# A change to a kernel

A Trainium2 kernel in raw Bass. Each change is traced through the code before it is run; then its result is given, and at the end why.

## The inputs

From the reference program:

~~~python
kernel_name = 'mk_seq_postln_d2_jaxref_r4_d9ccb4'
~~~

The reference program's inputs, by name, type and shape:

~~~text
L0_attn_x: float32 [4, 512, 512]
L0_attn_W_qkv: float32 [512, 3072]
L0_attn_W_out: float32 [2048, 512]
L0_attn_s: float32 [1, 8, 4]
L0_ffn_lut: float32 [16]
L0_ffn_gate_idx: int32 [1376, 512]
L0_ffn_up_idx: int32 [1376, 512]
L0_ffn_down_idx: int32 [512, 1376]
L1_attn_W_Q: float32 [32, 512, 64]
L1_attn_W_K: float32 [8, 512, 64]
L1_attn_W_V: float32 [8, 512, 64]
L1_attn_W_O: float32 [8, 64, 512]
L1_ffn_w_gate_up: float32 [4096, 512]
L1_ffn_w_proj: float32 [512, 2048]
~~~

## The kernel

This version passes the check below. Parts that the changes do not touch are left out, as marked.

~~~python
import itertools
from contextlib import ExitStack
import concourse.bass as bass
from concourse import mybir
ALU = mybir.AluOpType
ACT = mybir.ActivationFunctionType
AX = mybir.AxisListType
F32 = mybir.dt.float32
F32R = mybir.dt.float32r
BF16 = mybir.dt.bfloat16
U16 = mybir.dt.uint16
I32 = mybir.dt.int32
P = 128
B, L, D = 4, 512, 512
KT = D // P
QT = L // P
HD = 64
SCALE = HD ** -0.5
NKV = 8
GQ = 4
NPAIR = GQ // 2
GW = (GQ + 2) * HD
# ... lines 23 to 28 left out
TW = 2 * KT * P + D
# ... lines 30 to 40 left out
class Shared:
# ... lines 42 to 46 left out
    def semaphore(self, name):
        ctx, used = self.open[-1]
        used.append(ctx.enter_context(self.nc.semaphore(name)))
        return used[-1]
    def clear_old(self, sp):
        for sem in self.open[0][1]:
# ... lines 53 to 55 left out
def stand(s, engine):
    engine.sem_inc(s.stood, 1)
def mm3(nc, out, w, x, first=True, last=True, on_last=None):
    ins = None
    n = len(w)
    for i in range(n):
        (wh, wl), (xh, xl) = w[i], x[i]
        nc.tensor.matmul(out, wh, xh, start=first and i == 0, stop=False)
# ... lines 64 to 111 stand in the diff
COLS = {"q0": 0, "kv": P, "q1": 2 * P}
WFIRST = 2 * P
CANDS = LUT // 2
SEL = CANDS - 1
CAND_ORDER = (4, 5, 6, 7, 0, 1, 2, 3)
SWAP16 = [(j + 16) % 32 for j in range(32)]
def head_of(s, lag):
    return (s - lag) // 2
def first_attention(s, xT_hi, xT_lo):
    nc = s.nc
    with ExitStack() as ctx:
        sb = lambda name, shape, dt=F32: ctx.enter_context(nc.sbuf_tensor(name, shape, dt))
        sem = lambda name: s.semaphore(name)
        raw = sb("b_raw", [P, KT * GW])
        wq = [sb(f"b_wq_{n}", [P, KT, GW], F32R) for n in ("hi", "lo")]
        wo = [sb(f"b_wo_{n}", [P, NPAIR, D], F32R) for n in ("hi", "lo")]
        qs = sb("b_qs", [P, GQ, L], F32R)
# ... lines 129 to 131 left out
        rope_x = sb("b_rope_x", [P, L])
# ... lines 133 to 135 left out
        cos = sb("b_cos", [P, L])
        sin = sb("b_sin", [P, L])
        window = sb("b_window", [P, 2 * P], BF16)
        ident_bf = sb("b_ident_bf", [P, P], BF16)
        probs = sb("b_probs", [P, 2, QT, L])
        pT = [sb(f"b_pT_{n}", [P, 2, L], F32R) for n in ("hi", "lo")]
        o32 = sb("b_o32", [P, L])
        o = [sb(f"b_o_{n}", [P, NPAIR, L], F32R) for n in ("hi", "lo")]
# ... lines 144 to 155 left out
        idx = sb("b_idx", [P, LC], I32)
        bit0 = sb("b_bit0", [P, 2, LC], U16)
        bit = {i: sb(f"b_bit{i}", [P, LC], U16) for i in (1, 2, 3)}
        wsel = sb("b_wsel", [P, LC])
# ... lines 160 to 165 stand in the diff
        raw_hi = sem("b_raw_hi")
        raw_lo = sem("b_raw_lo")
        rope_m = sem("b_rope_m")
        rope_in = sem("b_rope_in")
        rope_sh = sem("b_rope_sh")
        rope_cos = sem("b_rope_cos")
        rope_sin = sem("b_rope_sin")
        rope_r = sem("b_rope_r")
        rope_hi = sem("b_rope_hi")
        rope_lo = sem("b_rope_lo")
        stacked = sem("b_stacked")
        v_m = sem("b_v_m")
        v_hi = sem("b_v_hi")
        v_done = sem("b_v_done")
# ... lines 180 to 189 left out
        t_ready = sem("b_t_ready")
# ... lines 191 to 196 left out
        o_norm = sem("b_o_norm")
        o_hi = sem("b_o_hi")
        o_lo = sem("b_o_lo")
        out_m = sem("b_out_m")
# ... lines 201 to 206 left out
        sel_done = sem("b_sel_done")
        w_stored = sem("b_w_stored")
        block = ctx.enter_context(nc.Block())
# ... lines 210 to 215 stand in the diff
                sp.wait_ge(rope_lo, block_index + 1)
                for to, of in zip(dst, srcs):
                    sp.dma_start(to.bitcast(F32), of.bitcast(F32)).then_inc(stacked, 16)
            def stack_queries(block_index, pair):
                lo, hi = slice(0, HD), slice(HD, P)
                stack(block_index,
                      (qs[lo, 2 * pair, :], qs[hi, 2 * pair, :], qs[lo, 2 * pair + 1, :], qs[hi, 2 * pair + 1, :]),
                      (rope_h[lo, :], rope_l[lo, :], rope_h[hi, :], rope_l[hi, :]))
            def stack_keys(block_index, par):
                lo, hi = slice(0, HD), slice(HD, P)
                stack(block_index, (kh[lo, par, :], kh[hi, par, :], kl[lo, par, :], kl[hi, par, :]),
                      (rope_h[lo, :], rope_h[lo, :], rope_l[lo, :], rope_l[lo, :]))
            def unit(g, b, before, this):
# ... lines 229 to 235 left out
                if b == 0:
                    sp.wait_ge(raw_lo, 3 * g + 1)
                    stand(s, sp)
                    sp.dma_start(raw_o, s.wout_d[g]).then_inc(raw_in, 16)
# ... lines 240 to 243 left out
                if b == 1:
                    sp.wait_ge(raw_lo, 3 * g + 2)
                    stand(s, sp)
                    sp.dma_start(raw_w, s.wqkv_d[g + 1]).then_inc(raw_in, 16)
                if before:
                    sp.wait_ge(s_ready, STEPS * u)
                    stand(s, sp)
                stack_keys(NBLOCK * u + 3, (b + 1) % 2)
                sp.wait_ge(bit_done, 3 * u + 3)
                stand(s, sp)
                sp.dma_start(idx[:], s.idx_d[u + 1]).then_inc(idx_in, 16)
# ... lines 255 to 269 stand in the diff
                for b in range(B):
                    unit(g, b, True, True)
            unit(NKV, 0, True, False)
            sp.wait_ge(w_stored, 16 * LUT_CHUNKS)
            sp.wait_ge(stacked, 64 * (NBLOCK * UNITS + 2))
# ... lines 275 to 280 stand in the diff
                products = [(wq[a][:, i, cols], x[:, i, tok]) for i in range(KT)
                            for a, x in ((0, xT_hi), (0, xT_lo), (1, xT_hi))]
                for i in range(first, last):
                    ins = nc.tensor.matmul(s.M[:], *products[i], start=i == 0, stop=i == len(products) - 1)
                if last == len(products):
                    ins.then_inc(rope_m, 1)
            def transpose_v():
                for t in range(QT):
                    last = nc.tensor.transpose(s.M[:, HD * t:HD * (t + 1)],
                                               rope_x[HD:P, P * t:P * (t + 1)], s.ident[HD:P, HD:P])
                last.then_inc(v_m, 1)
# ... lines 292 to 296 left out
            def project_out(t, bank):
                tok = slice(P * t, P * (t + 1))
                mm3(nc, bank, [(o[0][:, p, tok], o[1][:, p, tok]) for p in range(NPAIR)],
                    [(wo[0][:, p, :], wo[1][:, p, :]) for p in range(NPAIR)]).then_inc(out_m, 1)
            def early_turn(g, b, st, before, this):
                u = B * g + b
                if st == 0 and this:
                    if before:
# ... lines 305 to 312 stand in the diff
                    if b == B - 1:
                        pe.wait_ge(raw_lo, 3 * g + 3)
                    project("kv", b + 1, 0, 4)
                if st == 2 and this:
                    project("kv", b + 1, 8, 12)
                if st == 3 and before:
                    if this:
                        pe.wait_ge(rope_in, NBLOCK * u + 4)
                    else:
                        pe.wait_ge(o_norm, 2 * u - 1)
# ... lines 323 to 332 stand in the diff
                    t = {6: 1, 7: 3}[st]
                    project_out(t, s.M[:] if this else s.S[:, t, :])
            def late_turn(g, b, st, before, this):
                u = B * g + b
                if st == 0 and this:
# ... lines 338 to 352 stand in the diff
                    if b == 1:
                        pe.wait_ge(raw_lo, 3 * g + 2)
                    pe.wait_ge(o_lo, 2 * u)
                    project_out(0, s.M[:] if this else s.S[:, 0, :])
                if st == 6 and before:
                    if this:
                        pe.wait_ge(x_added, QT * (u - 1) + 2)
                    project_out(2, s.M[:] if this else s.S[:, 2, :])
                if st == 7 and this:
                    if before:
                        pe.wait_ge(x_added, QT * u)
                    else:
                        pe.wait_ge(rope_in, 5)
                    pe.wait_ge(spread_done, 2 * u + 1)
                    transpose_spread()
            def scores(g, b, st, before):
# ... lines 369 to 371 left out
                if st == 0:
                    pe.wait_ge(stacked, 64 * (NBLOCK * u + 2))
                if st == 4:
                    pe.wait_ge(stacked, 64 * (NBLOCK * u + 3))
# ... lines 376 to 378 left out
                tiles = [2 * c + i for i in range(2)]
# ... lines 380 to 382 left out
                for bank, t in zip(banks, tiles):
                    lo = max(0, t - 1) * P
# ... lines 385 to 390 left out
            def transposes(g, b, st, before):
# ... lines 392 to 395 left out
                for i in range(2):
# ... lines 397 to 402 left out
                    last.then_inc(t_ready, 1)
            def values(g, b, st, before):
# ... lines 405 to 407 left out
                if c == 0:
                    if head == 0:
                        pe.wait_ge(v_done, u + 1)
# ... lines 411 to 420 left out
            def unit(g, b, before, this):
                for st in range(STEPS):
# ... lines 423 to 425 left out
                    early_turn(g, b, st, before, this)
                    if this:
                        scores(g, b, st, before)
# ... lines 429 to 441 stand in the diff
                for b in range(B):
                    unit(g, b, True, True)
            unit(NKV, 0, True, False)
        @block.gpsimd
        def _(pool):
            def rotate(r, rows):
                pool.wait_ge(rope_sh, r + 1)
                nc.gpsimd.tensor_tensor(rope_x[rows, :], rope_x[rows, :], cos[rows, :], ALU.mult).then_inc(rope_cos, 1)
                nc.gpsimd.tensor_tensor(rope_s[rows, :], rope_s[rows, :], sin[rows, :], ALU.mult).then_inc(rope_sin, 1)
                pool.wait_ge(rope_cos, r + 1)
                pool.wait_ge(rope_sin, r + 1)
                nc.gpsimd.tensor_tensor(rope_x[rows, :], rope_x[rows, :], rope_s[rows, :], ALU.add).then_inc(rope_r, 1)
            def rope_rest(r, rows):
                pool.wait_ge(rope_hi, r + 1)
                nc.gpsimd.tensor_tensor(rope_l[rows, :], rope_x[rows, :], rope_h[rows, :].bitcast(F32),
                                        ALU.subtract).then_inc(rope_lo, 1)
            def denominators(pair, p):
# ... lines 459 to 463 left out
                nc.gpsimd.tensor_tensor(den[:], rs[:, two, :], es[:, two, :], ALU.add).then_inc(den_sum, 1)
            def spread_out(pair):
                pool.wait_ge(den_done, pair + 1)
                if not isinstance(pair, int) or pair > 0:
                    pool.wait_ge(rb_m, pair)
                stand(s, pool)
                nc.gpsimd.tensor_copy(spread[:], rden[:].rearrange("p h t -> p t h").unsqueeze(3)
                                      .to_broadcast([P, QT, 2, HD])).then_inc(spread_done, 1)
            def o_rest(pair, p):
                pool.wait_ge(o_hi, pair + 1)
                nc.gpsimd.tensor_tensor(o[1][:, p, :], o32[:], o[0][:, p, :].bitcast(F32),
                                        ALU.subtract).then_inc(o_lo, 1)
# ... lines 476 to 484 left out
            def put_candidate(b, i):
                j = CAND_ORDER[i]
                out = (four, odd, two, odd, wsel, odd, two, odd)[i]
                nc.gpsimd.tensor_scalar(out[:], bit0[:, b % 2, :], lut_step[:, j:j + 1], lut[:, 2 * j:2 * j + 1],
                                        ALU.mult, ALU.add).then_inc(cand_done, 1)
            def weight_rest(count, part, whi, wlo):
                pool.wait_ge(raw_hi, count)
                nc.gpsimd.tensor_tensor(wlo, part, whi.bitcast(F32), ALU.subtract).then_inc(raw_lo, 1)
            def unit(g, b, before, this):
                u = B * g + b
                full, half = slice(0, P), slice(0, HD)
                for st in range(STEPS):
# ... lines 497 to 499 left out
                        denominators(2 * u - 1, 1)
                    if st == 1 and this:
                        rotate(NBLOCK * u + 2, full)
# ... lines 503 to 515 stand in the diff
                        rotate(NBLOCK * u + 3, half)
                        candidate(u, 3)
                        put_candidate(b, 3)
                        rope_rest(NBLOCK * u + 3, half)
# ... lines 520 to 525 left out
                    if st == 5 and this:
# ... lines 527 to 529 left out
                        spread_out(2 * u)
                        rotate(NBLOCK * u + 4, full)
                    if st == 6 and this:
                        rope_rest(NBLOCK * u + 4, full)
                        candidate(u, 6)
                        put_candidate(b, 6)
                        if b == 2:
                            weight_rest(3 * g + 3, raw_w[:, :, W_FIRST], wq[0][:, :, W_FIRST], wq[1][:, :, W_FIRST])
# ... lines 538 to 549 stand in the diff
            for g in range(1, NKV):
                for b in range(B):
                    unit(g, b, True, True)
            unit(NKV, 0, True, False)
        @block.scalar
        def _(act):
            def rope_evacuate(r, v_read):
                act.wait_ge(rope_m, r + 1)
                if not isinstance(r, int) or r > 0:
                    act.wait_ge(rope_lo, r)
                if v_read is not None:
                    act.wait_ge(v_m, v_read)
                nc.scalar.copy(rope_x[:], s.M[:]).then_inc(rope_in, 1)
            def rope_split(r, rows):
                act.wait_ge(rope_r, r + 1)
                if not isinstance(r, int) or r > 0:
                    act.wait_ge(stacked, 64 * r)
                nc.scalar.copy(rope_h[rows, :], rope_x[rows, :]).then_inc(rope_hi, 1)
            def low_half(g, b, st):
# ... lines 569 to 573 left out
                nc.scalar.copy(o32[HD * (head % 2):HD * (head % 2 + 1), :], s.O[HD:P, :]).then_inc(o_low, 1)
            def low_half_first(g, b, st):
                act.wait_ge(av_done, head_of(st, 5) + 1)
                nc.scalar.copy(o32[HD * (head_of(st, 5) % 2):HD * (head_of(st, 5) % 2 + 1), :],
                               s.O[HD:P, :]).then_inc(o_low, 1)
# ... lines 579 to 607 left out
            def o_split(pair, p):
                act.wait_ge(o_norm, pair + 1)
                nc.scalar.copy(o[0][:, p, :], o32[:]).then_inc(o_hi, 1)
            def weight_split(count, part, whi):
                act.wait_ge(raw_in, 16 * count)
                nc.scalar.copy(whi, part).then_inc(raw_hi, 1)
            def unit(g, b, before, this):
                u = B * g + b
                full, half = slice(0, P), slice(0, HD)
                for st in range(STEPS):
# ... lines 618 to 625 left out
                    if this if st >= 3 else before:
                        j = STEPS * u + st - 3
                        for i in range(2):
                            act.wait_ge(t_ready, 2 * j + 1 + i)
                            nc.scalar.copy(pT[0][:, i, :], s.T[:, i, :]).then_inc(t_hi, 1)
# ... lines 631 to 642 left out
                    if st == 0:
                        rope_evacuate(NBLOCK * u + 2, None)
                    if st == 1:
                        rope_split(NBLOCK * u + 2, full)
                    if st == 3:
# ... lines 648 to 656 stand in the diff
                        weight_split(2 * g + 3, raw_w[:, :, W_FIRST], wq[0][:, :, W_FIRST])
# ... lines 658 to 671 stand in the diff
                for b in range(B):
                    unit(g, b, True, True)
            unit(NKV, 0, True, False)
        @block.vector
        def _(dve):
            word = idx[:].bitcast(U16).rearrange("p (n two) -> p n two", two=2)[:, :, 0]
            def take_bit0(u, b):
                dve.wait_ge(idx_in, 16 * (u + 1))
                stand(s, dve)
# ... lines 681 to 695 left out
            def maximum(g, b, st):
                n = STEPS * (B * g + b) + st
                dve.wait_ge(s_ready, n + 1)
                nc.vector.reduce_max(mx[:, st % 2, :], s.S[:, 2 * (st % 2):2 * (st % 2) + 2, :], AX.X).then_inc(mx_done, 1)
# ... lines 700 to 705 left out
            def add_halves(g, b, st):
# ... lines 707 to 709 left out
                nc.vector.tensor_tensor(o32[rows, :], s.O[0:HD, :], o32[rows, :], ALU.add).then_inc(o_add, 1)
            def normalise(pair):
                dve.wait_ge(rb_m, pair + 1)
                dve.wait_ge(o_add, 2 * pair + 2)
                nc.vector.tensor_tensor(o32[:], o32[:], s.M[:], ALU.mult).then_inc(o_norm, 1)
            def add_output(u, b, t, bank):
                dve.wait_ge(out_m, QT * u + t + 1)
                xt = s.x[:, QT * (b % B) + t, :]
                nc.vector.tensor_tensor(xt, xt, bank, ALU.add).then_inc(x_added, 1)
            def rope_swap(r, rows):
                dve.wait_ge(rope_in, r + 1)
                stand(s, dve)
                nc.vector.stream_shuffle(rope_s[rows, :], rope_x[rows, :], SWAP16).then_inc(rope_sh, 1)
            def v_split(v_index, par):
                dve.wait_ge(v_m, v_index + 1)
                mv = s.M[:, 0:QT * HD].rearrange("p (t d) -> p t d", t=QT)
                nc.vector.tensor_copy(v[:, par, :, 0:HD], mv).then_inc(v_hi, 1)
                dve.wait_ge(v_hi, v_index + 1)
                nc.vector.tensor_tensor(v[:, par, :, HD:P], mv, v[:, par, :, 0:HD].bitcast(F32),
                                        ALU.subtract).then_inc(v_done, 1)
            def unit(g, b, before, this):
                u = B * g + b
                full, half = slice(0, P), slice(0, HD)
# ... lines 733 to 738 stand in the diff
                            nc.vector.tensor_tensor(pT[1][:, i, :], s.T[:, i, :], pT[0][:, i, :].bitcast(F32),
                                                    ALU.subtract).then_inc(t_lo, 1)
                    if st == 3 and before:
                        normalise(2 * u - 1)
                    if st in (6, 7) and before:
                        t = {6: 1, 7: 3}[st]
                        add_output(u - 1, b - 1, t, s.M[:] if this else s.S[:, t, :])
                    if this:
                        maximum(g, b, st)
                    if st == 0 and b == 0 and this:
                        if before:
                            dve.wait_ge(nm_ready, STEPS * u)
                            stand(s, dve)
                        nc.vector.tensor_scalar(nsink_g[:], sink[:, bass.ds(GQ * g, GQ)], -1.0, None,
                                                ALU.mult).then_inc(sink_done, 1)
                    if st == 1 and before:
# ... lines 755 to 762 stand in the diff
                        add_output(u - 1, b - 1, 2, s.M[:] if this else s.S[:, 2, :])
                    if st == 7 and this:
                        normalise(2 * u)
                    if st == 0 and before:
                        select(u - 1, 6)
                    if st == 0 and this:
                        rope_swap(NBLOCK * u + 2, full)
# ... lines 770 to 783 left out
                    if st == 5:
                        rope_swap(NBLOCK * u + 4, full)
                        select(u, 3)
                    if st == 6:
                        select(u, 4)
# ... lines 789 to 800 stand in the diff
            for g in range(1, NKV):
                for b in range(B):
                    unit(g, b, True, True)
            unit(NKV, 0, True, False)
class Norm:
    def __init__(self, nc, ctx, name, keeps=True, semaphore=None):
        self.keeps = keeps
        sb = lambda n, shape, dt=F32: ctx.enter_context(nc.sbuf_tensor(f"{name}n_{n}", shape, dt))
        semaphore = semaphore or (lambda n: ctx.enter_context(nc.semaphore(n)))
        sem = lambda n: semaphore(f"{name}n_{n}")
# ... lines 811 to 822 left out
        self.t_ready = sem("t_ready")
        self.t_hi = sem("t_hi")
        self.t_lo = sem("t_lo")
def norm_stats(s, n, x_of, b, dve, half=None):
    nc = s.nc
    tiles = range(QT) if half is None else range(QT // 2 * half, QT // 2 * (half + 1))
# ... lines 829 to 834 left out
    if half != 0:
        dve.wait_ge(n.mv_done, QT * b + QT)
        nc.vector.tensor_scalar(n.var[:], n.mv[:, :, 1], EPS, None, ALU.add).then_inc(n.var_done, 1)
def norm_apply(s, n, x_of, xn, b, dve, half=None):
# ... lines 839 to 843 left out
    for t in range(QT) if half is None else range(QT // 2 * half, QT // 2 * (half + 1)):
        nc.vector.tensor_scalar(xn[:, t, :], x_of(t), n.mv[:, t, 0:1], n.rstd[:, t:t + 1],
                                ALU.subtract, ALU.mult).then_inc(n.xn_done, 1)
# ... lines 847 to 866 left out
def transpose_tensor(s, n, xn, b, pe, tiles=range(KT)):
    nc = s.nc
    pe.wait_ge(n.xn_done, QT * b + QT)
    for kt in tiles:
# ... lines 871 to 876 left out
    for kt in range(KT):
        act.wait_ge(n.t_ready, KT * b + kt + 1)
        s.nc.scalar.copy(xT[0][:, kt, :], s.T[:, kt % 2, :]).then_inc(n.t_hi, 1)
def transpose_vector(s, n, xT, b, dve, tiles=range(KT)):
    for kt in tiles:
# ... lines 882 to 893 left out
WQ_PIECES = 8
WQ_COLS = KT * D // WQ_PIECES
def first_ffn(s, whi, wlo, wq_sum):
    nc = s.nc
    w32 = s.w32_d.rearrange("p c n -> p (c n)")
    with ExitStack() as ctx:
        sb = lambda name, shape, dt=F32: ctx.enter_context(nc.sbuf_tensor(name, shape, dt))
        sem = lambda name: s.semaphore(name)
        n = Norm(nc, ctx, "d", keeps=False, semaphore=sem)
        wq_part = sb("d_wq_part", [P, WQ_COLS])
        xT = [sb(f"d_xT_{m}", [P, KT, L], F32R) for m in ("hi", "lo")]
        silu = sb("d_silu", [P, L])
        h = [sb(f"d_h_{m}", [P, 2, L], F32R) for m in ("hi", "lo")]
# ... lines 907 to 935 left out
        block = ctx.enter_context(nc.Block())
# ... lines 937 to 943 left out
        def _(sp):
# ... lines 945 to 955 left out
            def load_wq(i):
                g, part = divmod(i, WQ_PIECES)
                cols = slice(WQ_COLS * part, WQ_COLS * (part + 1))
# ... lines 959 to 981 left out
        def _(pe):
            def batch(b, after):
                def project(out, base, it):
                    w = width(it)
                    cols = [TW * it + (base * KT + kt) * w for kt in range(KT)]
                    return mm3(nc, out, [(whi[:, c:c + w], wlo[:, c:c + w]) for c in cols],
                               [(xT[0][:, kt, :], xT[1][:, kt, :]) for kt in range(KT)])
# ... lines 989 to 1032 left out
        def _(pool):
            def weight_rest(it):
                cols = weights_of(it)
                pool.wait_ge(w_hi, it + 1)
                nc.gpsimd.tensor_tensor(wlo[:, cols], wlo[:, cols].bitcast(F32), whi[:, cols].bitcast(F32),
                                        ALU.subtract).then_inc(w_lo, 1)
            weight_rest(0)
            weight_rest(1)
            for it in range(2, IT):
                weight_rest(it)
            pool.wait_ge(wq_in, 16)
            for i in range(WQ_PIECES * (GQ - 1)):
                cols = slice(WQ_COLS * (i % WQ_PIECES), WQ_COLS * (i % WQ_PIECES + 1))
                pool.wait_ge(wq_part_in, 16 * (i + 1))
                if i >= WQ_PIECES:
                    pool.wait_ge(wq_added, i)
                nc.gpsimd.tensor_tensor(wq_sum[:, cols], wq_sum[:, cols], wq_part[:], ALU.add).then_inc(wq_added, 1)
        @block.scalar
        def _(act):
            def weight_split(it):
                cols = weights_of(it)
# ... lines 1054 to 1087 left out
        def _(dve):
# ... lines 1089 to 1158 left out
    b, st = divmod(n, E_STEPS)
# ... lines 1160 to 1166 left out
    b, st = divmod(n, E_STEPS)
# ... lines 1168 to 1171 left out
def second_attention(s, w, pool_of_rows):
    nc = s.nc
    with ExitStack() as ctx:
        sb = lambda name, shape, dt=F32: ctx.enter_context(nc.sbuf_tensor(name, shape, dt))
        sem = lambda name: s.semaphore(name)
        n_ = Norm(nc, ctx, "e", keeps=False, semaphore=sem)
        xT = [sb(f"e_xT_{m}", [P, KT, L], F32R) for m in ("hi", "lo")]
# ... lines 1179 to 1181 left out
        hi = sb("e_hi", [P, L], F32R)
        lo = sb("e_lo", [P, L], F32R)
        qs = sb("e_qs", [P, 2, 2, L], F32R)
# ... lines 1185 to 1187 left out
        probs = sb("e_probs", [P, 2, QT, L])
        pT = [sb(f"e_pT_{m}", [P, 2, L], F32R) for m in ("hi", "lo")]
        o = [sb(f"e_o_{m}", [P, E_SLOTS, L], F32R) for m in ("hi", "lo")]
# ... lines 1191 to 1206 left out
        stacked = sem("e_stacked")
# ... lines 1208 to 1211 left out
        v_done = sem("e_v_done")
# ... lines 1213 to 1219 left out
        t_ready = sem("e_t_ready")
# ... lines 1221 to 1226 left out
        o_norm = sem("e_o_norm")
        o_hi = sem("e_o_hi")
        o_lo = sem("e_o_lo")
        out_m = sem("e_out_m")
        x_added = sem("e_x_added")
        block = ctx.enter_context(nc.Block())
        LOW, HIGH = slice(0, HD), slice(HD, P)
        @block.sync
        def _(sp):
# ... lines 1236 to 1248 left out
            for g in range(B * E_PAIRS):
                to = qs[:, g % 2]
# ... lines 1251 to 1260 left out
        def _(pe):
            freed = []
            def project(name, g, first, last, bank):
                b, j = divmod(g, E_PAIRS)
                i = "qkv".index(name)
                cols = slice(P * j, P * (j + 1))
                if first == 0:
                    pe.wait_ge(n_.t_lo, KT * (b + 1))
                    if freed:
                        pe.wait_ge(*freed.pop())
                products = [(w[a][:, i, kt, cols], xT[x][:, kt, :]) for kt in range(KT) for a, x in ((0, 0), (0, 1), (1, 0))]
                for p in range(first, last):
                    ins = nc.tensor.matmul(bank, *products[p], start=p == 0, stop=p == len(products) - 1)
                if last == len(products):
                    if name == "v":
                        ins.then_inc(vT_ready, 1)
                        freed.append((vT_in, g + 1))
                    else:
                        ins.then_inc(m_ready, 1)
                        freed.append((m_in, 2 * g + "qk".index(name) + 1))
            def turn_x(b, kt):
                pe.wait_ge(n_.xn_done, QT * (b + 1))
                pe.wait_ge(*freed.pop())
                for t in range(QT):
                    last = nc.tensor.transpose(s.M[:, P * t:P * (t + 1)], s.x[:, QT * b + t, P * kt:P * (kt + 1)],
                                               s.ident[:])
                last.then_inc(n_.t_ready, 1)
                freed.append((n_.t_lo, KT * b + kt + 1))
# ... lines 1289 to 1311 left out
            def scores(n):
# ... lines 1313 to 1320 left out
                tiles = [(s.S[:, 2 * c + i, :], 2 * c + i) for i in range(2)]
# ... lines 1322 to 1401 left out
        def _(pool):
# ... lines 1403 to 1405 left out
            def spread_out(g):
                pool.wait_ge(rden_done, g + 1)
                if g > 0:
                    pool.wait_ge(rb_m, g)
                nc.gpsimd.tensor_copy(spread[:], rden[:].rearrange("p h t -> p t h").unsqueeze(3)
                                      .to_broadcast([P, QT, 2, HD])).then_inc(spread_done, 1)
# ... lines 1412 to 1429 left out
        def _(act):
# ... lines 1431 to 1446 left out
            def turned_high(b, kt, bank):
                act.wait_ge(n_.t_ready, KT * b + kt + 1)
                nc.scalar.copy(xT[0][:, kt, :], bank).then_inc(n_.t_hi, 1)
# ... lines 1450 to 1516 left out
        def _(dve):
# ... lines 1518 to 1520 left out
            def turned_low(b, kt, bank):
                dve.wait_ge(n_.t_hi, KT * b + kt + 1)
                nc.vector.tensor_tensor(xT[1][:, kt, :], bank, xT[0][:, kt, :].bitcast(F32),
                                        ALU.subtract).then_inc(n_.t_lo, 1)
            def v_split(g):
                mv = s.M[:].rearrange("p (t h d) -> p t h d", t=QT, h=2)
                dve.wait_ge(v_m, g + 1)
                if g >= 2:
                    dve.wait_ge(av_done, 2 * (g - 1))
                nc.vector.tensor_copy(v[:, g % 2, :, :, 0:HD], mv).then_inc(v_hi, 1)
                dve.wait_ge(v_hi, g + 1)
                nc.vector.tensor_tensor(v[:, g % 2, :, :, HD:P], mv, v[:, g % 2, :, :, 0:HD].bitcast(F32),
                                        ALU.subtract).then_inc(v_done, 1)
            def maximum(n):
# ... lines 1535 to 1539 left out
                cols = slice(0, L) if c else slice(0, 3 * P)
# ... lines 1541 to 1546 left out
            def add_halves(head):
                rows = slice(HD * (head % 2), HD * (head % 2 + 1))
                of = o32[rows, head // 2 % 2, :]
                dve.wait_ge(o_low, head + 1)
                nc.vector.tensor_tensor(of, s.O[0:HD, :], of, ALU.add).then_inc(o_add, 1)
            def normalise(g):
                of = o32[:, g % 2, :]
# ... lines 1554 to 1566 left out
            def weight_rest(i):
                dve.wait_ge(w_hi, i + 1)
                nc.vector.tensor_tensor(w[1][:, i], probs[:, (i - 1) % 2], w[0][:, i].bitcast(F32),
                                        ALU.subtract).then_inc(w_lo[i], 1)
# ... lines 1571 to 1611 left out
def last_ffn(s, w):
    nc = s.nc
    with ExitStack() as ctx:
        sb = lambda name, shape, dt=F32: ctx.enter_context(nc.sbuf_tensor(name, shape, dt))
        sem = lambda name: ctx.enter_context(nc.semaphore(name))
# ... lines 1617 to 1620 left out
        xT = [sb(f"f_xT_{m}", [P, KT, L], F32R) for m in ("hi", "lo")]
        silu = sb("f_silu", [P, L])
        h32 = sb("f_h32", [P, 2, L])
        h = [sb(f"f_h_{m}", [P, 2, L], F32R) for m in ("hi", "lo")]
# ... lines 1625 to 1649 left out
        block = ctx.enter_context(nc.Block())
        @block.sync
        def _(sp):
            for it in range(HT):
                if it == 2:
                    s.clear_old(sp)
                if it >= 2:
                    sp.wait_ge(widened, it - 1)
                per = TC // QP
                sp.dma_start(raw[:, it % 2, :].rearrange("p (q n) -> p q n", q=per),
                             s.wq_d[per * it:per * (it + 1)].rearrange("q p n -> p q n")).then_inc(raw_in[it % 2], 16)
            with sp.Fori(0, B) as b:
                sp.wait_ge(n2.xn_done, QT * b + QT)
                sp.dma_start(s.out_d[b].rearrange("(t p) d -> p t d", p=P), y[:]).then_inc(stored, 16)
            sp.wait_ge(stored, 16 * B)
        @block.tensor
        def _(pe):
            def batch(b, after):
                def project(out, col):
                    for kt in range(KT):
                        lhs = w[:, col + P * kt:col + P * (kt + 1)]
                        nc.tensor.matmul(out, lhs, xT[0][:, kt, :], start=kt == 0, stop=False)
                        last = nc.tensor.matmul(out, lhs, xT[1][:, kt, :], start=False, stop=kt == KT - 1)
                    return last
# ... lines 1674 to 1711 left out
        def _(pool):
            def batch(b, after):
                pool.wait_ge(sums_ready, b)
                for it in range(HT):
                    pool.wait_ge(h_done, HT * b + it + 1)
                    pool.wait_ge(squares_done, HT * b + it)
                    out = squares if it == 0 else square
                    ins = nc.gpsimd.tensor_tensor(out[:], h32[:, it % 2, :], h32[:, it % 2, :], ALU.mult)
                    ins.then_inc(squared, 1)
                    pool.wait_ge(squared, HT * b + it + 1)
                    if it == 0:
                        pool.sem_inc(squares_done, 1)
                    else:
                        nc.gpsimd.tensor_tensor(squares[:], squares[:], square[:], ALU.add).then_inc(squares_done, 1)
                    if after and it == NORM_IT + 4:
                        norm_keep(s, n, xn, b + 1, pool)
            norm_keep(s, n, xn, 0, pool)
            with pool.Fori(0, B - 1) as b:
                batch(b, True)
            batch(B - 1, False)
        @block.scalar
        def _(act):
# ... lines 1734 to 1763 left out
        def _(dve):
            nc.vector.memset(ones[:], 1.0).then_inc(ones_done, 1)
            def batch(b, before, after):
# ... lines 1767 to 1782 left out
                nc.vector.tensor_scalar(ms[:], s.M[:, 0:2 * QT].rearrange("p (t o) -> p t o", o=2)[:, :, 0],
                                        1.0 / HID, RMS_EPS, ALU.mult, ALU.add).then_inc(ms_done, 1)
# ... lines 1785 to 1790 left out
                for t in range(QT):
                    nc.vector.scalar_tensor_tensor(y[:, t, :], s.S[:, t, :], rrms[:, t:t + 1], s.x[:, QT * b + t, :],
                                                   ALU.mult, ALU.add).then_inc(x_added, 1)
# ... lines 1794 to 1801 left out
def build(nc, a, out):
    with ExitStack() as ctx:
        s = Shared(nc)
        s.out_d = out
        s.x_d, s.wqkv_d, s.wout_d, s.sink_d = a["x"], a["wqkv"], a["wout"], a["sink"]
        s.lut_d, s.idx_d, s.wt_d = a["lut"], a["idx"], a["w_ternary"]
        s.w_q_d, s.w_k_d, s.w_v_d, s.w_o_d = a["w_q"], a["w_k"], a["w_v"], a["w_o"]
        s.cos_d, s.sin_d, s.ident_d, s.window_d = a["cos"], a["sin"], a["ident"], a["window"]
        s.causal_d, s.blocks_d = a["causal"], a["blocks"]
        s.w32_d = nc.dram_tensor("w32", [P, LUT_CHUNKS, LC], F32).ap()
        s.wq_d = nc.dram_tensor("wq", [Q_PIECES, P, QP], BF16).ap()
        s.stood = ctx.enter_context(nc.semaphore("stood"))
        s.S = ctx.enter_context(nc.psum_tensor("S", [P, QT, L], F32))
        s.T = ctx.enter_context(nc.psum_tensor("T", [P, 2, L], F32))
        s.O = ctx.enter_context(nc.psum_tensor("O", [P, L], F32))
        s.M = ctx.enter_context(nc.psum_tensor("M", [P, L], F32))
        s.x = ctx.enter_context(nc.sbuf_tensor("x", [P, B * QT, D], F32))
        s.ident = ctx.enter_context(nc.sbuf_tensor("ident", [P, P], F32))
        with ExitStack() as c:
# ... lines 1821 to 1827 stand in the diff
            with ExitStack() as c:
                whi, wlo = (c.enter_context(nc.sbuf_tensor(f"ffn_{n}", [P, LUT_COLS], F32R)) for n in ("hi", "lo"))
                s.begin()
                first_ffn(s, whi, wlo, wq_sum)
                s.drop_old()
            with ExitStack() as c:
                w = [c.enter_context(nc.sbuf_tensor(f"w2_{n}", [P, 4, KT, D], F32R)) for n in ("hi", "lo")]
# ... lines 1835 to 1840 left out
def _lay_out(i):
# ... lines 1842 to 1846 left out
    for g in range(NKV):
        q = [heads[:, GQ * g + h, turn] for h in range(GQ)]
        kv = [heads[:, GQ * NKV + g, turn], heads[:, (GQ + 1) * NKV + g, :]]
        cols = q[0:2] + kv + q[2:4]
# ... lines 1851 to 1858 left out
    for it in range(IT):
# ... lines 1860 to 1867 left out
    tiles = lambda m: m.reshape(KT, P, -1).transpose(1, 0, 2)
    wq = i["L1_attn_W_Q"].reshape(NKV, GQ, D, HD).transpose(1, 2, 0, 3).reshape(GQ, D, NKV * HD)
    a["w_q"] = np.stack([tiles(m) for m in wq])
    for name, of in (("w_k", "L1_attn_W_K"), ("w_v", "L1_attn_W_V")):
# ... lines 1872 to 1901 left out
~~~

## The check

Each version is built for the chip and then run in the instruction-level simulator with its race detector on. The run must end, and the outputs must be finite and agree with the reference within bounds. A version can fail by a data race, a semaphore race, a deadlock, NaN or inf, wrong values, a read of memory that it has not written, or a refusal by the build. The simulator fills memory that was never written with NaN and refuses most reads of bytes that still belong to an earlier tile.

## Change 1, to the kernel above

~~~diff
--- before.py
+++ after.py
@@ -64,48 +64,6 @@
         nc.tensor.matmul(out, wh, xl, start=False, stop=False)
         ins = nc.tensor.matmul(out, wl, xh, start=False, stop=last and i == n - 1)
     return ins
-def load_and_transpose(s, xT_hi, xT_lo):
-    nc = s.nc
-    with ExitStack() as ctx:
-        sem = lambda name: s.semaphore(name)
-        x_in = [sem(f"a_x_in{b}") for b in range(B)]
-        ident_in = sem("a_ident_in")
-        t_ready = sem("a_t_ready")
-        hi_done = sem("a_hi_done")
-        lo_done = sem("a_lo_done")
-        block = ctx.enter_context(nc.Block())
-        @block.sync
-        def _(sp):
-            sp.dma_start(s.ident[:], s.ident_d).then_inc(ident_in, 16)
-            for b in range(B):
-                sp.dma_start(s.x[:, QT * b:QT * (b + 1), :],
-                             s.x_d[b].rearrange("(t p) d -> p t d", p=P)).then_inc(x_in[b], 16)
-        @block.tensor
-        def _(pe):
-            pe.wait_ge(ident_in, 16)
-            for b in range(B):
-                pe.wait_ge(x_in[b], 16)
-                for kt in range(KT):
-                    n = b * KT + kt
-                    if n >= 2:
-                        pe.wait_ge(lo_done, n - 1)
-                    for t in range(QT):
-                        last = nc.tensor.transpose(s.T[:, n % 2, P * t:P * (t + 1)],
-                                                   s.x[:, QT * b + t, P * kt:P * (kt + 1)], s.ident[:])
-                    last.then_inc(t_ready, 1)
-        @block.scalar
-        def _(act):
-            for n in range(B * KT):
-                act.wait_ge(t_ready, n + 1)
-                nc.scalar.copy(xT_hi[:, n % KT, L * (n // KT):L * (n // KT + 1)],
-                               s.T[:, n % 2, :]).then_inc(hi_done, 1)
-        @block.vector
-        def _(dve):
-            for n in range(B * KT):
-                cols = slice(L * (n // KT), L * (n // KT + 1))
-                dve.wait_ge(hi_done, n + 1)
-                nc.vector.tensor_tensor(xT_lo[:, n % KT, cols], s.T[:, n % 2, :],
-                                        xT_hi[:, n % KT, cols].bitcast(F32), ALU.subtract).then_inc(lo_done, 1)
 STEPS = 2 * GQ
 UNITS = B * NKV
 NBLOCK = 3
@@ -160,6 +118,16 @@
         odd = sb("b_odd", [P, LC])
         two = sb("b_two", [P, LC])
         four = sb("b_four", [P, LC])
+        x_in = [sem(f"b_x_in{b}") for b in range(B)]
+        ident_in = sem("b_ident_in")
+        xt_ready = sem("b_xt_ready")
+        xt_hi = sem("b_xt_hi")
+        xt_lo = sem("b_xt_lo")
+        first_cos = sem("b_first_cos")
+        first_sin = sem("b_first_sin")
+        first_r = sem("b_first_r")
+        first_hi = sem("b_first_hi")
+        first_lo = sem("b_first_lo")
         const_in = sem("b_const_in")
         window_cast = sem("b_window_cast")
         raw_in = sem("b_raw_in")
@@ -210,6 +178,10 @@
         raw_w = raw[:].rearrange("p (k n) -> p k n", k=KT)
         raw_o = raw[:, 0:NPAIR * D].rearrange("p (k n) -> p k n", k=NPAIR)
         W_FIRST, W_REST = slice(0, WFIRST), slice(WFIRST, GW)
+        first_x, first_s = probs[:, 0, 0, :], probs[:, 0, 1, :]
+        first_h, first_l = pT[0][:, 0, :], pT[1][:, 0, :]
+        turn_banks = [s.T[:, 0, :], s.T[:, 1, :], s.S[:, 1, :], s.S[:, 2, :], s.S[:, 3, :]]
+        nturn = len(turn_banks)
         @block.sync
         def _(sp):
             def stack(block_index, dst, srcs):
@@ -255,15 +227,26 @@
                 sp.wait_ge(s_ready, STEPS * u + STEPS // 2)
                 stand(s, sp)
                 stack_queries(NBLOCK * u + 4, 0)
+            def load_x(b):
+                sp.dma_start(s.x[:, QT * b:QT * (b + 1), :],
+                             s.x_d[b].rearrange("(t p) d -> p t d", p=P)).then_inc(x_in[b], 16)
+            sp.dma_start(s.ident[:], s.ident_d).then_inc(ident_in, 16)
+            load_x(0)
             sp.dma_start(raw_w, s.wqkv_d[0]).then_inc(raw_in, 16)
+            sp.dma_start(rope_x[:, 0:2 * P], s.window_d).then_inc(const_in, 16)
             sp.dma_start(cos[:], s.cos_d).then_inc(const_in, 16)
             sp.dma_start(sin[:], s.sin_d).then_inc(const_in, 16)
             sp.dma_start(sink[:], s.sink_d).then_inc(const_in, 16)
             sp.dma_start(lut[:], s.lut_d).then_inc(const_in, 16)
-            sp.dma_start(rope_x[:, 0:2 * P], s.window_d).then_inc(const_in, 16)
+            for b in range(1, B):
+                load_x(b)
             sp.dma_start(idx[:], s.idx_d[0]).then_inc(idx_in, 16)
             stack_keys(0, 0)
-            stack_queries(1, 0)
+            lo, hi = slice(0, HD), slice(HD, P)
+            sp.wait_ge(first_lo, 1)
+            for to, of in ((qs[lo, 0, :], first_h[lo, :]), (qs[hi, 0, :], first_l[lo, :]),
+                           (qs[lo, 1, :], first_h[hi, :]), (qs[hi, 1, :], first_l[hi, :])):
+                sp.dma_start(to.bitcast(F32), of.bitcast(F32)).then_inc(stacked, 16)
             for b in range(B):
                 unit(0, b, b > 0, True)
             for g in range(1, NKV):
@@ -275,6 +258,21 @@
             sp.wait_ge(raw_in, 16 * (2 * NKV + 1))
         @block.tensor
         def _(pe):
+            def turn_x(b, tiles=range(KT)):
+                if tiles[0] == 0:
+                    pe.wait_ge(x_in[b], 16)
+                for kt in tiles:
+                    n = KT * b + kt
+                    if n >= nturn:
+                        pe.wait_ge(xt_lo, n - nturn + 1)
+                    for t in range(QT):
+                        last = nc.tensor.transpose(turn_banks[n % nturn][:, P * t:P * (t + 1)],
+                                                   s.x[:, QT * b + t, P * kt:P * (kt + 1)], s.ident[:])
+                    last.then_inc(xt_ready, 1)
+            def project_first():
+                cols = slice(COLS["q0"], COLS["q0"] + P)
+                return mm3(nc, s.S[:, 0, :], [(wq[0][:, i, cols], wq[1][:, i, cols]) for i in range(KT)],
+                           [(xT_hi[:, i, 0:L], xT_lo[:, i, 0:L]) for i in range(KT)])
             def project(name, b, first, last):
                 cols = slice(COLS[name], COLS[name] + P)
                 tok = slice(L * (b % B), L * (b % B + 1))
@@ -305,8 +303,6 @@
                         pe.wait_ge(o_norm, 2 * u - 1)
                     if b == 0 and before:
                         pe.wait_ge(raw_lo, 3 * g + 1)
-                    if not before:
-                        pe.wait_ge(rope_in, 2)
                     project("q1", b, 0, 6)
                 if st == 1 and this:
                     pe.wait_ge(rope_in, NBLOCK * u + 3)
@@ -323,10 +319,14 @@
                     pe.wait_ge(spread_done, 2 * u)
                     transpose_spread()
                 if st == 4 and this:
-                    pe.wait_ge(v_done, u + 2)
-                    project("q0", b + 1, 0, 4)
+                    if before:
+                        pe.wait_ge(o_norm, 2 * u)
+                    else:
+                        pe.wait_ge(rope_in, NBLOCK * u + 4)
+                    stand(s, pe)
+                    transpose_v()
                 if st == 5 and this:
-                    project("q0", b + 1, 8, 12)
+                    project("q0", b + 1, 6, 12)
                 if st in (6, 7) and before:
                     if this:
                         pe.wait_ge(x_added, QT * (u - 1) + (1 if st == 6 else 3))
@@ -338,15 +338,9 @@
                     project("q1", b, 6, 12)
                 if st == 1 and this:
                     project("kv", b + 1, 4, 8)
-                if st == 3 and this:
-                    if before:
-                        pe.wait_ge(o_norm, 2 * u)
-                    else:
-                        pe.wait_ge(rope_in, NBLOCK * u + 4)
-                    stand(s, pe)
-                    transpose_v()
                 if st == 4 and this:
-                    project("q0", b + 1, 4, 8)
+                    pe.wait_ge(v_done, u + 2)
+                    project("q0", b + 1, 0, 6)
                 if st == 5 and before:
                     if this:
                         pe.wait_ge(rope_in, NBLOCK * u + 5)
@@ -429,13 +423,20 @@
                     late_turn(g, b, st, before, this)
                     if late:
                         values(g, b, st, before)
-            pe.wait_ge(window_cast, 2)
+            pe.wait_ge(ident_in, 16)
+            turn_x(0)
             pe.wait_ge(raw_lo, 1)
+            pe.wait_ge(xt_lo, KT)
             project("kv", 0, 0, 12)
+            project_first().then_inc(rope_m, 1)
+            turn_x(1)
             pe.wait_ge(rope_in, 1)
             transpose_v()
+            for b in range(2, B):
+                turn_x(b)
+            pe.wait_ge(window_cast, 2)
             pe.wait_ge(v_done, 1)
-            project("q0", 0, 0, 12)
+            pe.wait_ge(xt_lo, KT * B)
             for b in range(B):
                 unit(0, b, b > 0, True)
             for g in range(1, NKV):
@@ -503,13 +504,12 @@
                         candidate(u, 0)
                         put_candidate(b, 0)
                         rope_rest(NBLOCK * u + 2, full)
+                    if st == 1 and before:
+                        spread_out(2 * u - 1)
+                    if st == 1 and this:
                         for i in (1, 2):
                             candidate(u, i)
                             put_candidate(b, i)
-                        if b == 1:
-                            weight_rest(3 * g + 2, raw_o, wo[0][:], wo[1][:])
-                    if st == 2 and before:
-                        spread_out(2 * u - 1)
                     if st == 2 and this and b == B - 1:
                         weight_rest(3 * g + 4, raw_w[:, :, W_REST], wq[0][:, :, W_REST], wq[1][:, :, W_REST])
                     if st == 3 and this:
@@ -538,12 +538,15 @@
                     if st == 7 and this:
                         candidate(u, 7)
                         put_candidate(b, 7)
+                        if b == 0:
+                            weight_rest(3 * g + 2, raw_o, wo[0][:], wo[1][:])
+            weight_rest(1, raw_w, wq[0][:], wq[1][:])
             pool.wait_ge(const_in, 16 * 5)
-            weight_rest(1, raw_w, wq[0][:], wq[1][:])
             rotate(0, slice(0, HD))
             rope_rest(0, slice(0, HD))
-            rotate(1, slice(0, P))
-            rope_rest(1, slice(0, P))
+            pool.wait_ge(rope_lo, 1)
+            for count in (rope_cos, rope_sin, rope_r, rope_lo):
+                pool.sem_inc(count, 1)
             pool.wait_ge(lut_diff, 1)
             for b in range(B):
                 unit(0, b, b > 0, True)
@@ -648,9 +651,9 @@
                         rope_split(NBLOCK * u + 3, half)
                     if st == 6:
                         rope_split(NBLOCK * u + 4, full)
-                    if st == 0 and b == 1:
+                    if st == 7 and b == 0:
                         if before:
-                            act.wait_ge(out_m, QT * (u - 1))
+                            act.wait_ge(out_m, QT * u)
                         weight_split(2 * g + 2, raw_o, wo[0][:])
                     if st == 5 and b == 2:
                         act.wait_ge(rope_m, NBLOCK * u + 5)
@@ -658,14 +661,29 @@
                     if st == 1 and b == B - 1:
                         act.wait_ge(rope_m, NBLOCK * u + 3)
                         weight_split(2 * g + 3, raw_w[:, :, W_REST], wq[0][:, :, W_REST])
+            def turned_high(b, tiles=range(KT)):
+                for kt in tiles:
+                    n = KT * b + kt
+                    act.wait_ge(xt_ready, n + 1)
+                    nc.scalar.copy(xT_hi[:, kt, L * b:L * (b + 1)], turn_banks[n % nturn]).then_inc(xt_hi, 1)
+            turned_high(0, (0, 1))
             weight_split(1, raw_w, wq[0][:])
+            turned_high(0, (2, 3))
             act.wait_ge(const_in, 16 * 5)
             nc.scalar.copy(window[:], rope_x[:, 0:2 * P]).then_inc(window_cast, 1)
             nc.scalar.copy(ident_bf[:], s.ident[:]).then_inc(window_cast, 1)
+            act.wait_ge(window_cast, 2)
             rope_evacuate(0, None)
+            act.wait_ge(rope_m, 2)
+            nc.scalar.copy(first_x, s.S[:, 0, :]).then_inc(rope_in, 1)
+            turned_high(1)
             rope_split(0, slice(0, HD))
-            rope_evacuate(1, 1)
-            rope_split(1, slice(0, P))
+            act.wait_ge(rope_hi, 1)
+            act.sem_inc(rope_hi, 1)
+            act.wait_ge(first_r, 1)
+            nc.scalar.copy(first_h, first_x).then_inc(first_hi, 1)
+            for b in range(2, B):
+                turned_high(b)
             for b in range(B):
                 unit(0, b, b > 0, True)
             for g in range(1, NKV):
@@ -733,6 +751,8 @@
                 for st in range(STEPS):
                     if st % 2 and (this if st >= 5 else before):
                         add_halves(g, b, st)
+                    if st == 4 and this:
+                        v_split(u + 1, (b + 1) % 2)
                     if this if st >= 3 else before:
                         for i in range(2):
                             dve.wait_ge(t_hi, 2 * (STEPS * u + st - 3) + 1 + i)
@@ -755,8 +775,6 @@
                         reciprocals(2 * u - 1)
                     if st == 5 and this:
                         reciprocals(2 * u)
-                    if st == 3 and this:
-                        v_split(u + 1, (b + 1) % 2)
                     if st == 5 and before:
                         add_output(u - 1, b - 1, 0, s.M[:] if this else s.S[:, 0, :])
                     if st == 6 and before:
@@ -789,12 +807,33 @@
                     if st == 7:
                         select(u, 5)
                         take_bit0(u + 1, b + 1)
+            def turned_low(b, tiles=range(KT)):
+                for kt in tiles:
+                    n = KT * b + kt
+                    cols = slice(L * b, L * (b + 1))
+                    dve.wait_ge(xt_hi, n + 1)
+                    nc.vector.tensor_tensor(xT_lo[:, kt, cols], turn_banks[n % nturn], xT_hi[:, kt, cols].bitcast(F32),
+                                            ALU.subtract).then_inc(xt_lo, 1)
+            turned_low(0)
+            rope_swap(0, slice(0, HD))
+            dve.wait_ge(rope_in, 2)
             dve.wait_ge(const_in, 16 * 5)
+            stand(s, dve)
+            nc.vector.stream_shuffle(first_s, first_x, SWAP16).then_inc(rope_sh, 1)
+            nc.vector.tensor_tensor(first_x, first_x, cos[:], ALU.mult).then_inc(first_cos, 1)
+            dve.wait_ge(rope_sh, 2)
+            nc.vector.tensor_tensor(first_s, first_s, sin[:], ALU.mult).then_inc(first_sin, 1)
+            dve.wait_ge(first_cos, 1)
+            dve.wait_ge(first_sin, 1)
+            nc.vector.tensor_tensor(first_x, first_x, first_s, ALU.add).then_inc(first_r, 1)
+            turned_low(1)
+            v_split(0, 0)
+            dve.wait_ge(first_hi, 1)
+            nc.vector.tensor_tensor(first_l, first_x, first_h.bitcast(F32), ALU.subtract).then_inc(first_lo, 1)
+            for b in range(2, B):
+                turned_low(b)
             pairs = lut[:].rearrange("p (j two) -> p j two", two=2)
             nc.vector.tensor_tensor(lut_step[:], pairs[:, :, 1], pairs[:, :, 0], ALU.subtract).then_inc(lut_diff, 1)
-            rope_swap(0, slice(0, HD))
-            v_split(0, 0)
-            rope_swap(1, slice(0, P))
             take_bit0(0, 0)
             for b in range(B):
                 unit(0, b, b > 0, True)
@@ -1821,7 +1860,6 @@
             xT_hi = c.enter_context(nc.sbuf_tensor("xT_hi", [P, KT, B * L], F32R))
             xT_lo = c.enter_context(nc.sbuf_tensor("xT_lo", [P, KT, B * L], F32R))
             s.begin()
-            load_and_transpose(s, xT_hi, xT_lo)
             first_attention(s, xT_hi, xT_lo)
         with ExitStack() as kept:
             wq_sum = kept.enter_context(nc.sbuf_tensor("wq_sum", [P, KT * D], F32))
~~~

### Trace

1. Hunks, in order.
- `load_and_transpose` and its Block and eight semaphores go.
- Thirteen semaphores are added: `x_in`, `ident_in`, `xt_*`, `first_*`.
- Aliases: `first_x`, `first_s` on `probs[:, 0, 0/1]`; `first_h`, `first_l` on `pT[0/1][:, 0]`; five `turn_banks` (T0, T1, S1, S2, S3).
- SP: x and ident loads move in; block 1 is stacked from `first_h`/`first_l`.
- PE: `turn_x`, `project_first` (bank S0). `transpose_v` moves from late st 3 to early st 4. q0 is split 0-6 and 6-12 instead of three parts.
- Pool: `spread_out(2u-1)` moves from st 2 to st 1; `raw_o` rest moves from b=1 st 1 to b=0 st 7. Block 1 becomes four `sem_inc`.
- ScalarE: `raw_o` split moves to b=0 st 7; new prologue.
- VectorE: `v_split` moves from st 3 to the head of st 4; new prologue.

2. Turn banks. `if n >= nturn: pe.wait_ge(xt_lo, n - nturn + 1)`. n=0..3 take T0, T1, S1, S2 and n=4 takes S3, all without a wait. n=5 reuses T0 and needs `xt_lo` 1, which is low half 0. n=9 needs 5, n=15 (T0, after n=10) needs 11. Each low half follows its `xt_hi`, so both readers are finished. Five 2 KiB banks plus S0 and M are distinct, so PE writes meet no reader in the same bank.

3. Does the prologue deadlock?
- PE: n=0..3, `raw_lo` 1, `xt_lo` 4, kv (`rope_m` 1), first (`rope_m` 2), n=4..7 (needs at most `xt_lo` 3), `rope_in` 1, `transpose_v`, n=8..15, `window_cast` 2, `v_done` 1, `xt_lo` 16.
- ScalarE: high 0,1; `raw_in` 16; high 2,3; `const_in` 80; casts; `rope_m` 1; `rope_m` 2; high 4..7; `rope_r` 1; `first_r` 1; high 8..15.
- VectorE: low 0..3; `rope_in` 1; `rope_in` 2; first rotation; low 4..7; `v_m` 1; `first_hi` 1; low 8..15.
- Pool: `raw_hi` 1, constants, `rope_sh` 1, `rope_hi` 1, `rope_lo` 1, increments.
PE n=8 needs `xt_lo` 4, already met; n=9 needs 5, from low 4, which of PE's turns needs none after n=4. `rope_r` 1 comes from Pool with no wait on block 1. No cycle.

4. Can the window data in `rope_x` be overwritten early? The DMA fills `rope_x[:, 0:2 * P]`; the cast reads it, then `act.wait_ge(window_cast, 2)` precedes `rope_evacuate(0, None)`. The five DMAs on `const_in` are window, cos, sin, sink, lut, matching `16 * 5`. The cast of `s.ident` needs `ident_in`: ScalarE has waited `xt_ready` 1, which PE raises after `ident_in` 16.

5. Counts that stand in for block 1. `rope_in` reaches 2 by the `first_x` copy, `rope_sh` 2 by the second shuffle, `rope_hi` 2 by `act.sem_inc` after waiting for 1. Pool waits `rope_lo` 1 before the four `sem_inc`, so its own earlier increments have landed. Is any early wait met by the wrong increment? SP's `rope_lo` 1 and Pool's `rope_hi` 1 can only be met by block 0, since each stand-in increment follows it. `stacked` gets 64 from keys and 64 from the four new DMAs; `rope_split(2)` waits 128, all eight. The wait for 64 alone left with `rope_split(1)`.

6. Unit 0's `rope_evacuate(2, None)` has lost the `v_read` of the old `rope_evacuate(1, 1)`. Does it overwrite `rope_x[HD:P]` under `transpose_v`? It waits `rope_m` 3, raised by q1's last matmul. PE waited `v_done` 1 before q1, so the transposes are finished. The removed `rope_in` 2 guarded M after q0; M is now last read by `v_split(0, 0)`, covered by that same `v_done` 1.

7. First rotation on VectorE. The shuffle reads `first_x`, then the cos multiply writes it with no wait between. The Trainium skill's Vector page warns that a same-engine read-after-write needs a semaphore; this pair is write-after-read, left here to an unproven inference that the later stream trails the earlier reads. The read-after-write pairs are guarded: `rope_sh` 2 before the sin product, `first_cos` and `first_sin` before the add. `first_l` waits `first_hi`, itself after `first_r`. `cos`, `sin` and `lut` follow VectorE's `const_in` wait.

8. Reuse of `probs` and `pT`. Attention's first scores wait `stacked` 128, after `first_lo` and after the DMAs have read `first_h` and `first_l`. The visible `pT` writes in unit 0 start at st 3, after transposes of probabilities. Lines 579 to 607, with the exponentials, are left out; their inputs are scores, which come after `stacked`. S0's reuse is behind the same chain (`rope_in` 2 → `first_lo` → `stacked`). S1 to S3 and T are behind PE's `xt_lo` 16.

9. The new stacking. Old mapping for pair 0: `rope_h[lo]`, `rope_l[lo]`, `rope_h[hi]`, `rope_l[hi]` into qs 0 lo, 0 hi, 1 lo, 1 hi. The new list matches with `first_h`, `first_l`. `project_first` uses columns q0 and tokens 0:L, so values agree; `xt_lo` 4 and `raw_lo` 1 cover its operands.

10. M in a steady unit, u=5. kv is evacuated (`rope_in` 19), the spread transpose is read by `normalise(9)` at st 3 (`o_norm` 10), PE early st 4 waits `o_norm` 10 and writes V, `v_split(6)` runs at VectorE's st 4 head, PE late st 4 waits `v_done` 7 and projects q0 0..6, early st 5 does 6..12 and raises `rope_m` 20. All twelve products run once, with `start` only at 0. `rope_x[HD:P]` is untouched by `rotate(..., half)`, and `rope_evacuate(3u+4, ...)` follows the q0 that follows `v_done`. At u=0 the wait is `rope_in` 4. VectorE reaches `v_split` having issued only st 3 work, and PE's turn comes before its st 4 scores, so neither waits ahead of itself. `add_halves` of st 3 still precedes the overwrite of the old `v` parity.

11. `raw_o` move. At b=0 the wait is `out_m >= QT * u`; unit u runs the four output projections of u-1, t=3 at PE early st 7, so old `wo` is no longer read. With g=0, b=0 there is no reader. The count order 3g+2, 3g+3, 3g+4 for `raw_lo` is kept; b=1 late st 5 still waits 3g+2. PE's st 7 turn needs `x_added` from VectorE st 6, which does not need ScalarE's end of st 7. SP loads `raw_o` in unit b=0 after `raw_lo` 3g+1, already met. No cycle appears.

12. `spread_out(2u-1)` at Pool st 1 needs `den_done` from VectorE's st 1 reciprocals, whose sum Pool made at st 1, and `rb_m` 2u-1 from PE late st 7 of u-1. The delayed candidates 1 and 2 are not visibly needed before those reciprocals; the selects in lines 770 to 783 are left out. In the final unit the branch is `before` alone, so PE st 3's `spread_done` 2u is still supplied.

13. Weighing. No printed line leads to a failure. Five semaphores net are added, and no SBUF. The riskiest new access is first-block data in `probs` and `pT`, closed by PE's `stacked` 128 wait after `first_lo`; next is the in-place cos multiply after the shuffle, which no wait closes. The forecast is a pass, with residual doubt on left-out waits.

Verdict before the run: it passes the check (chance of passing: 82 in 100).

### Result

The version passed the check. It also gave the right result on a Trainium2 chip.

## Why change 1 passed

A near version failed with a semaphore race:

~~~text
SemaphoreRace: Pool (I-10118) waits for semaphore $126 b_rope_hi >= 1, which can be met by Activation (I-12342) (incremented it to 1) and also by Activation (I-12343) (incremented it to 2): on hardware the wait may pass after either.
~~~

From that version to this one:

~~~diff
--- before.py
+++ after.py
@@ -124,5 +124,4 @@
         xt_hi = sem("b_xt_hi")
         xt_lo = sem("b_xt_lo")
-        first_in = sem("b_first_in")
         first_cos = sem("b_first_cos")
         first_sin = sem("b_first_sin")
@@ -430,5 +429,5 @@
             pe.wait_ge(xt_lo, KT)
             project("kv", 0, 0, 12)
-            project_first().then_inc(first_in, 1)
+            project_first().then_inc(rope_m, 1)
             turn_x(1)
             pe.wait_ge(rope_in, 1)
@@ -676,8 +675,9 @@
             act.wait_ge(window_cast, 2)
             rope_evacuate(0, None)
-            act.wait_ge(first_in, 1)
+            act.wait_ge(rope_m, 2)
             nc.scalar.copy(first_x, s.S[:, 0, :]).then_inc(rope_in, 1)
             turned_high(1)
             rope_split(0, slice(0, HD))
+            act.wait_ge(rope_hi, 1)
             act.sem_inc(rope_hi, 1)
             act.wait_ge(first_r, 1)
~~~

The easiest place to break was the stand-in count on `rope_hi`. Block 1 is now rotated through `first_x`, so ScalarE raises `rope_hi` by hand with `act.sem_inc(rope_hi, 1)`, just after block 0's `nc.scalar.copy(rope_h[rows, :], rope_x[rows, :]).then_inc(rope_hi, 1)`. Pool's `rope_rest(0, ...)` waits `rope_hi` 1 before it reads `rope_h`.

The line that holds it is `act.wait_ge(rope_hi, 1)` before the `sem_inc`: the hand-made increment cannot issue until the copy's own has landed, so only the copy can bring the count to 1.

The near version lacks that line. Its message says Pool's wait for `b_rope_hi >= 1` can be met by Activation I-12342 and also by I-12343; likely these are the copy and the `sem_inc`. The rule is in the message and agrees with the Trainium skill's PSUM page: a sequencer-only instruction waits for earlier engine instructions to be dispatched, not completed. The `sem_inc` could then fire first, and Pool would subtract an unfinished `rope_h` (not run on a chip). Pool's own four increments have the matching guard, `pool.wait_ge(rope_lo, 1)`.

The trace in hindsight. The forecast was right. Step 5 decided it: its words "after waiting for 1" are the line `act.wait_ge(rope_hi, 1)`, which makes "each stand-in increment follows it" true for `rope_hi`, and it names Pool's counterpart on `rope_lo`. Step 13 ranked the `probs` and `pT` reuse as riskiest, while the near version failed at the stand-in count.

Recounts hold: `rope_m` 3 from q1 in unit 0, `rope_in` 19, `v_done` 7 and `rope_m` 20 at u=5, `xt_lo` 11 for n=15.

Steps 8 and 12 leaned on left-out lines, and step 7 on an inference that a later stream trails earlier reads. The check found no fault there, and the chip's result was right.

To carry over. When a hand-made `sem_inc` stands in for a dropped step, check that it is ordered after its engine's own earlier engine-attached increment on that semaphore, as by a wait for it, or after another engine's wait for the lower count; otherwise that wait can be met by either one.
